# A change to a kernel

A Trainium2 kernel in raw Bass. Each change is traced through the code before it is run; then its result is given, and at the end why.

## The kernel

This version passes the check below. Parts that the changes do not touch are left out, as marked.

~~~python
import math
from contextlib import ExitStack
import concourse.bass as bass
from concourse import mybir
F32 = mybir.dt.float32
BF16 = mybir.dt.bfloat16
I32 = mybir.dt.int32
U32 = mybir.dt.uint32
ALU = mybir.AluOpType
ACT = mybir.ActivationFunctionType
AX = mybir.AxisListType.X
P = 128
NB, S = 2, 1024
N = NB * S
NT = N // P
QT = S // P
C = 512
NC = N // C
TPC = C // P
NH, HD = 16, 4
VD = 2 * HD + 1
NG = NB * 8
GB = 3
RH = 32
# ... lines 25 to 30 stand in the diff
OUT_POS = 5
CREDIT = 3
STEPS = 16
MAX_PER_STEP = (3, 2, 2, 2, 3, 2, 2, 2, 3, 2, 2, 2, 3, 2, 0, 0)
OUT_STEP = 2
E0, F0 = 8, 512
E1, F1 = 16, 176
# ... lines 38 to 40 left out
CP = -(-CAP // CR)
# ... lines 42 to 46 left out
R_B1A, R_B1B, R_BB, R_BQKV = 0, 4 * E0, 8 * E0, 8 * E0 + 4
R_GB = R_BQKV + 3
R_LNW, R_SUBLN = R_GB + 6, R_GB + 7
R_N = R_SUBLN + 1
# ... lines 51 to 54 left out
def program(nc, ctx, a, out):
    def sb(name, shape, dt=F32):
        return ctx.enter_context(nc.sbuf_tensor(name, shape, dt))
    def sem(name):
        return ctx.enter_context(nc.semaphore(name))
    ident = sb("ident", [P, P])
# ... lines 61 to 66 stand in the diff
    zeros = XS[:].rearrange("p t d -> p (t d)")[:, N - 2 * N // 4:N]
    XT = sb("XT", [P, N])
# ... lines 69 to 76 stand in the diff
    lams = sb("lams", [P, 8])
    gfac = sb("gfac", [P, 1])
    VR = sb("VR", [R_N, P])
    VC = sb("VC", [P, R_N])
    wo = sb("wo", [P, P])
    wg0 = sb("wg0", [P, E0])
    bg0 = sb("bg0", [P, E0])
    b2 = sb("b2", [E0, P])
    rev0 = sb("rev0", [P, E0])
# ... lines 86 to 90 left out
    rw = sb("rw", [P, E1])
    rbb = sb("rbb", [P, E1])
# ... lines 93 to 100 left out
    with ExitStack() as first:
        def sa(name, shape, dt=F32):
            return first.enter_context(nc.sbuf_tensor(name, shape, dt))
        wq2 = sa("wq2", [P, 4, P])
        cosT = sa("cosT", [P, S])
        sinT = sa("sinT", [P, S])
        ra = sa("ra", [P, 2, C])
        rb = sa("rb", [P, 2, C])
        parts = sa("parts", [P, 2, 3, N], BF16)
        ones_rows = sa("ones_rows", [NG * 4, 2, S], BF16)
        KM = [sa(f"KM{u}", [P, 4, S], BF16) for u in range(GB)]
        QG = [sa(f"QG{u}", [P, S], BF16) for u in range(GB)]
        Q2 = [sa(f"Q2{u}", [P, S], BF16) for u in range(GB)]
        VG = [sa(f"VG{u}", [P, QT, 2, VD]) for u in range(GB)]
        V = sa("V", [P, QT, NB * NH, VD])
        E = [sa(f"E{u}", [P, 4, C]) for u in range(3)]
        mx = [sa(f"mx{u}", [P, QT, 4]) for u in range(GB)]
        TM = sa("TM", [P, QT, 4, RH], BF16)
# ... lines 119 to 124 stand in the diff
    Lb = sb("Lb", [P, NT, E1])
    oh = sb("oh", [P, 2, NT, E1])
    top = sb("top", [P, 8, NT])
    WE = sb("WE", [P, NT, E0])
    WET = sb("WET", [E0, N])
# ... lines 130 to 134 left out
    gs = sb("gs", [P, 2, C])
    G = sb("G", [P, 2, 4, C])
    HT = sb("HT", [P, NB, S + 3])
    QF = sb("QF", [P, N])
    KF = sb("KF", [P, N])
    VF = sb("VF", [P, N])
    X0 = sb("X0", [P, NT, P])
    cwm = sb("cwm", [P, 4, P])
    cwt = sb("cwt", [P, 4, P])
    w3t = sb("w3t", [P, 3, P])
    wbt = sb("wbt", [P, 4, P])
# ... lines 146 to 160 left out
    XE = VF[:, 0:EB * CR * RW].rearrange("p (b r w) -> p b r w", b=EB, r=CR)
# ... lines 162 to 164 left out
    HS = sb("HS", [FT, 2, C])
    H = sb("H", [FT, 2, 2, C])
    YE = KF[:, 0:EB * CR * P].rearrange("p (b r d) -> p b r d", b=EB, r=CR)
    YG = G[:].rearrange("p u f c -> p (u f c)").rearrange("p (t k d) -> p t k d", k=2, d=P)
    SM = [ctx.enter_context(nc.psum_tensor(f"SM{i}", [P, 2 * C], F32)) for i in range(2)]
    ST = [ctx.enter_context(nc.psum_tensor(f"ST{i}", [P, C], F32)) for i in range(3)]
    PV = ctx.enter_context(nc.psum_tensor("PVp", [P, C], F32))
    BK = [SM[0][:, 0:C], SM[0][:, C:2 * C], SM[1][:, 0:C], SM[1][:, C:2 * C],
          ST[0][:, :], ST[1][:, :], ST[2][:, :], PV[:, :]]
    qrows = nc.dram_tensor("qrows", [NG, 4, RH, S], BF16, kind="Internal").ap()
    krows = nc.dram_tensor("krows", [NG, 4, RH, S], BF16, kind="Internal").ap()
    xslots = nc.dram_tensor("xslots", [SLOTS, RW], F32, kind="Internal").ap()
    orows = nc.dram_tensor("orows", [2 * N, P], F32, kind="Internal").ap()
    in_x, in_w, in_tab, in_v, in_ffn, in_mix, in_moe = (sem(n) for n in (
        "in_x", "in_w", "in_tab", "in_v", "in_ffn", "in_mix", "in_moe"))
    const_set = sem("const_set")
# ... lines 181 to 192 left out
    s_ready, s_taken = sem("s_ready"), sem("s_taken")
# ... lines 194 to 197 left out
    var_ready, std_ready = sem("var_ready"), sem("std_ready")
    tok_ready = sem("tok_ready")
    tr_ready, tr_taken = sem("tr_ready"), sem("tr_taken")
    mo_ready, mo_taken = sem("mo_ready"), sem("mo_taken")
    fm_ready = sem("fm_ready")
    r0_ready, r0_exp, we_ready = sem("r0_ready"), sem("r0_exp"), sem("we_ready")
# ... lines 204 to 211 left out
    up_ready, gelu_done = sem("up_ready"), sem("gelu_done")
    lg_ready, prob_exp, prob_sub = sem("lg_ready"), sem("prob_exp"), sem("prob_sub")
# ... lines 214 to 221 left out
    qkv_ready, qkv_taken, pool_done = sem("qkv_ready"), sem("qkv_taken"), sem("pool_done")
# ... lines 223 to 225 left out
    result_ready, stored = sem("result_ready"), sem("stored")
# ... lines 227 to 234 left out
    def use(g, pos):
        return 33 + 34 * g + pos
    @block.sync
    def _(sp):
# ... lines 239 to 241 left out
        sp.dma_start(ident[:], a["ident"]).then_inc(in_x, 16)
# ... lines 243 to 248 left out
        sp.dma_start(VR[R_SUBLN:R_SUBLN + 1, :].rearrange("o (h d) -> o h d", h=NH),
                     a["subln_g"].partition_broadcast(NH).unsqueeze(0)).then_inc(in_v, 16)
        for r, n in ((R_B1A, "b1a"), (R_B1B, "b1b")):
            sp.dma_start(VR[r:r + 4 * E0, :], a[n].rearrange("e (f p) -> (e f) p", p=P)).then_inc(in_v, 16)
        sp.dma_start(VR[R_BB:R_BB + 4, :], a["bb"].rearrange("(f p) -> f p", p=P)).then_inc(in_v, 16)
        for r, n in ((R_BQKV, "bq"), (R_BQKV + 1, "bk"), (R_BQKV + 2, "bv"), (R_GB, "ln_conv_g"),
                     (R_GB + 1, "ln_conv_b"), (R_GB + 2, "ln_attn_g"), (R_GB + 3, "ln_attn_b"),
                     (R_GB + 4, "ln_boom_g"), (R_GB + 5, "ln_boom_b"), (R_LNW, "ln_w")):
            sp.dma_start(VR[r:r + 1, :], a[n].unsqueeze(0)).then_inc(in_v, 16)
        sp.wait_ge(const_set, 2)
        for rws, dst in ((2, qrows), (0, krows)):
# ... lines 260 to 262 left out
            else:
                sp.dma_start(dst.rearrange("g a r t -> (g a) r t")[:, 0:2, :], ones_rows[:]).then_inc(pads_stored, 16)
# ... lines 265 to 287 left out
        sp.dma_start(wg0[:], a["Wg"]).then_inc(in_ffn, 16)
        sp.dma_start(bg0[:], a["bg"].partition_broadcast(P)).then_inc(in_ffn, 16)
        sp.dma_start(rev0[:], a["rev0"].partition_broadcast(P)).then_inc(in_ffn, 16)
        sp.dma_start(b2[:], a["b2"]).then_inc(in_ffn, 16)
# ... lines 292 to 298 left out
        sp.dma_start(rw[:], a["router_w"]).then_inc(in_moe, 16)
        sp.dma_start(rowid[:], a["rowid"]).then_inc(in_moe, 16)
        for dst, n in ((rbb[:], "router_b"), (rev1[:], "rev1"), (base1[:], "base1"), (seg[:], "seg")):
            sp.dma_start(dst, a[n].partition_broadcast(P)).then_inc(in_moe, 16)
# ... lines 303 to 306 left out
        sp.dma_start(xslots.rearrange("(e p r) d -> p e (r d)", e=E1, p=P),
                     empty.unsqueeze(1).to_broadcast([P, E1, CR * RW])).then_inc(zeroed, 16)
# ... lines 309 to 312 left out
        sp.wait_ge(pv_step, (NG - GB) * STEPS + CREDIT)
        load_group(0, NG - 1)
        sp.wait_ge(tok_ready, NC)
# ... lines 316 to 354 left out
        for t in range(0, NT, 4):
            sp.wait_ge(result_ready, t // 4 + 1)
            sp.dma_start(ov[:, t:t + 4, :], XS[:, t:t + 4, :]).then_inc(stored, 16)
        sp.wait_ge(stored, 16 * NT // 4)
    @block.gpsimd
    def _(pool):
# ... lines 361 to 364 left out
        pool.memset(V[:, :, :, 2 * HD:VD], 1.0).then_inc(const_set, 1)
        pool.wait_ge(const_set, 2)
# ... lines 367 to 377 left out
        pool.wait_ge(pv_step, (NG - GB) * STEPS + CREDIT)
        pool.tensor_copy(VG[0][:], V[:, :, 2 * (NG - 1):2 * NG, :]).then_inc(vg_ready, 1)
# ... lines 380 to 394 left out
        with pool.Fori(0, E1 // EB) as i:
            for b in range(EB):
                pool.wait_ge(ye_taken, i * EB + (b + 3))
                pool.sem_inc(rows_weighed, 1)
                for r in range(CR):
                    pool.indirect_dma_start(
                        orows[:, :], bass.IndirectOffsetOnAxis(ap=oid[0:CP, b, r:r + 1].bitcast(U32), axis=0),
                        YE[0:CP, b, r, :], None, bounds_check=2 * N - 1, oob_is_err=False).then_inc(y_scattered[b], 16)
    @block.tensor
    def _(pe):
        pe.wait_ge(const_set, 2)
# ... lines 406 to 411 left out
        pe.transpose(BK[7][:, 0:R_N], VR[:], ident[0:R_N, 0:R_N]).then_inc(vec_ready, 1)
# ... lines 413 to 415 left out
        pe.sem_inc(pv_step, CREDIT)
# ... lines 417 to 431 left out
        def max_scores(v, k, pos, g):
            qt, aa = divmod(k, 4)
            slot = (1 + pos) % 2
            pe.wait_ge(s_taken, use(g, pos) + 1)
# ... lines 436 to 439 left out
        def max_rows(g, pos):
            slot = (1 + pos) % 2
            pe.wait_ge(tm_ready, g + 2)
            pe.wait_ge(s_taken, use(g, pos) + 1)
# ... lines 444 to 447 left out
        def turn_outputs(g, pos, phase):
            slot = (1 + pos) % 2
            pe.wait_ge(pv_evac, 2 * g + 1)
            pe.wait_ge(s_taken, use(phase, pos) + 1)
# ... lines 452 to 454 left out
        def group(g, u, round_, last):
# ... lines 456 to 460 left out
            def scores(s, aa):
                half, kt = divmod(s, QT)
                pe.wait_ge(exp_done, g * (4 * STEPS) + (4 * s + aa + 1))
                if s == 0 and aa == 0:
                    pe.wait_ge(s_taken, use(g, 0) + 2)
                pe.matmul(ST[(u + s + aa) % 3][:], KM[u][:, aa, P * kt:P * (kt + 1)],
                          Q2[u][:, C * half:C * (half + 1)], start=True, stop=True).then_inc(st_ready, 1)
            def outputs(s):
                half, kt = divmod(s, QT)
# ... lines 470 to 474 left out
                for aa in range(4):
                    ins = pe.matmul(PV[RH * aa:RH * aa + VD, :], VG[u][:, kt, aa // 2, :],
                                    E[(u + s) % 3][:, aa, :], start=(kt == 0), stop=(kt == QT - 1))
# ... lines 478 to 500 left out
        for k in range(4 * QT):
            max_scores(0, k, k - 33 + 34, -1)
        max_rows(-1, 4 * QT + 1)
        with pe.Fori(0, (NG - 1) // GB) as i:
            for u in range(GB):
# ... lines 506 to 530 stand in the diff
                ins = pe.transpose(BK[c][0:E0, P * k:P * (k + 1)], WE[:, TPC * c + k, :], ident[:])
            ins.then_inc(wet_ready, 1)
        for c in range(NC):
            pe.wait_ge(wet_taken, c + 1)
            for k in range(TPC):
                t = TPC * c + k
                ins = pe.matmul(BK[4 + c][:, P * k:P * (k + 1)], WET[:, P * t:P * (t + 1)], b2[:], start=True, stop=True)
            ins.then_inc(mo_ready, 1)
        pe.wait_ge(mo_taken, 2 * NC)
        pe.sem_inc(y_ready, 2)
        with pe.Fori(0, E0 // 2) as i:
            def up0(u, c, f):
                j = 16 * u + 4 * c + f
                pe.wait_ge(g_done, i * 32 + (j + 1))
                for y, w in ((0, w1a), (1, w1b)):
                    ins = pe.matmul(BK[2 * (j % 2) + y], w[:, u, P * f:P * (f + 1)], XT[:, C * c:C * (c + 1)],
                                    start=True, stop=True)
                ins.then_inc(ab_ready, 1)
            def down0(n):
# ... lines 550 to 552 left out
                for k in range(TPC):
# ... lines 554 to 566 left out
        pe.wait_ge(cwm_ready, 1)
        for bank, src, n in ((4, cwm, 4), (5, w3, 3), (6, wb, 4), (7, wu, 4)):
            if bank < 6:
                pe.wait_ge(acc_done, 32 + 5)
# ... lines 571 to 580 stand in the diff
                    lo = P * (t % QT) + tap
# ... lines 582 to 621 stand in the diff
                ins = pe.matmul(BK[2 * (j_parity(j)) + y][0:FT, 0:n], w(y), x, start=True, stop=True)
            ins.then_inc(gu_ready, 1)
        def shared_down(c):
            pe.wait_ge(h_done, 2 * c + 4)
            pe.wait_ge(shared_taken, c + 1)
            for k in range(TPC):
# ... lines 628 to 637 left out
        for c in range(NC):
            for f in range(2):
                up1(2 * c + f, XT[:, C * c:C * (c + 1)], C, lambda y, f=f: swg[:, y, FT * f:FT * (f + 1)])
# ... lines 641 to 643 left out
        def turn1(b, loads, e):
            pe.wait_ge(slots_loaded[b], loads)
            pe.wait_ge(xe_taken, e + 1)
            for r in range(CR):
                ins = pe.transpose(BK[6 + b % 2][:, CP * r:CP * (r + 1)], XE[0:CP, b, r, 0:P], ident[0:CP, 0:CP])
# ... lines 649 to 682 left out
    def _(act):
        chain = Chain(act, act_step)
        for c in range(NC):
            act.wait_ge(xT_ready, c + 1)
            act.copy(XT[:, C * c:C * (c + 1)], BK[c]).then_inc(xT_copied, 1)
        act.wait_ge(vec_ready, 1)
        act.copy(VC[:], BK[7][:, 0:R_N]).then_inc(vec_copied, 1)
        act.wait_ge(const_set, 2)
        act.wait_ge(lam_sum, 1)
        act.activation(lams[:, 2:4], lams[:, 0:2], ACT.Exp).then_inc(lam_exp, 1)
        for c in range(NC):
            act.wait_ge(v_ready, c + 1)
            b, kt = c // 2, TPC * (c % 2)
            act.copy(V[:, kt:kt + TPC, NH * b:NH * (b + 1), 0:2 * HD],
                     BK[2 * c].rearrange("p (k h d) -> p k h d", k=TPC, h=NH)).then_inc(v_copied, 1)
        act.wait_ge(zeroed, 16)
        act.sem_inc(exp_done, CREDIT)
        def evacuate(g, half):
            act.wait_ge(pv_step, g * STEPS + (QT * (half + 1) + CREDIT))
            act.copy(PVs[:, C * half:C * (half + 1)], PV[:]).then_inc(pv_evac, 1)
        def group(g, u, last):
            for s in range(STEPS):
# ... lines 705 to 711 left out
                if s == QT:
                    act.wait_ge(s_ready, g * 34 + (33 + OUT_POS + 1) if not last else use(NG - 1, 0) + 1)
                    evacuate(g, 0)
        with act.Fori(0, (NG - 1) // GB) as i:
            for u in range(GB):
# ... lines 717 to 750 stand in the diff
            act.wait_ge(wet_ready, c + 1)
            act.copy(WET[:, C * c:C * (c + 1)], BK[c][0:E0, :]).then_inc(wet_taken, 1)
        with act.Fori(0, E0 // 2) as i:
            for u in range(2):
                act.wait_ge(wec_ready, 2 * i + (u + 1))
                for c in range(NC):
                    for f in range(4):
                        j = 16 * u + 4 * c + f
                        act.wait_ge(ab_ready, i * 32 + (j + 1))
                        act.activation(gs[:, j % 2, :], BK[2 * (j % 2)], ACT.Silu,
                                       bias=B1c[:, u, f:f + 1]).then_inc(silu_done, 1)
        act.wait_ge(tw_ready, 4)
# ... lines 763 to 780 stand in the diff
            for f in range(4):
# ... lines 782 to 789 stand in the diff
        act.activation(Lb[:], La[:], ACT.Exp).then_inc(prob_exp, 1)
        for k in range(2):
            ins = act.copy(XI[:, :, k, 0:P], X[:])
        ins.then_inc(xi_ready, 1)
# ... lines 794 to 800 left out
        def weigh1(b, uses, e):
            act.wait_ge(ye_ready, e + 1)
            act.wait_ge(y_scattered[b], uses * (16 * CR) + 16)
            for r in range(CR):
                ins = act.activation(YE[0:CP, b, r, :], BK[4 + b % 2][0:CP, P * r:P * (r + 1)], ACT.Copy,
                                     scale=slotw[0:CP, b, r:r + 1])
# ... lines 807 to 809 left out
            for u in range(EB):
                silu1(i * EB + (u + 1))
                weigh1(u, i, i * EB + u)
        for e in range(E1 - EB + 1, E1):
# ... lines 814 to 820 stand in the diff
        dve.memset(KM[0][:], 0.0)
        dve.memset(PVs[:], 0.0)
        chain(dve.memset(XS[:], 0.0))
# ... lines 824 to 830 stand in the diff
        for w in range(2):
            src = wqkv[:, w, :].rearrange("p (g a d) -> p g a d", g=8, a=4)
            dst = wq2[:, 2 * w, :].rearrange("p (a g d) -> p g a d", a=4, g=8)
            swp = wq2[:, 2 * w + 1, :].rearrange("p (a g d) -> p g a d", a=4, g=8)
            scale = HD ** -0.5 if w == 0 else 1.0
            dve.tensor_scalar(dst, src, scale, None, ALU.mult)
            s5 = src.rearrange("p g a (h t) -> p g a h t", t=2)
            d5 = swp.rearrange("p g a (h t) -> p g a h t", t=2)
            for t in range(2):
                for aa in range(4):
                    ins = dve.tensor_scalar(d5[:, :, aa, :, t], s5[:, :, aa, :, 1 - t], scale, None, ALU.mult)
# ... lines 842 to 844 left out
        for j in range(2):
            dve.tensor_tensor(lamp[:, j, :], lamv[:, 2 * j, :], lamv[:, 2 * j + 1, :], ALU.mult)
        chain(dve.tensor_scalar(gfac[:], VC[:, R_SUBLN:R_SUBLN + 1], 1.0 - LAMBDA_INIT, None, ALU.mult))
        dve.reduce_sum(lams[:, 0:2], lamp[:], AX).then_inc(lam_sum, 1)
        dve.tensor_scalar(wo[:], wqkv[:, 3, :], gfac[:], None, ALU.mult)
        dve.wait_ge(in_tab, 32)
        for j in range(2 * NC):
            c, w = divmod(j, 2)
            tab = slice(C * (c % 2), C * (c % 2 + 1))
            r, q = ra[:, j % 2, :], rb[:, j % 2, :]
            out_ = [parts[:, w, p, C * c:C * (c + 1)] for p in range(3)]
            dve.wait_ge(qk_ready, j + 1)
            dve.tensor_tensor(r, BK[2 * (j % 4)], cosT[:, tab], ALU.mult)
            ins = dve.tensor_tensor(q, BK[2 * (j % 4) + 1], sinT[:, tab], ALU.mult)
            ins.then_inc(qk_taken, 1)
            dve.wait_ge(qk_taken, j + 1)
            chain(dve.tensor_tensor(r, r, q, ALU.add))
            chain(dve.tensor_copy(out_[0], r))
            chain(dve.tensor_tensor(r, r, out_[0], ALU.subtract))
            chain(dve.tensor_copy(out_[1], r))
            dve.tensor_tensor(out_[2], r, out_[1], ALU.subtract).then_inc(parts_ready, 1)
        dve.wait_ge(lam_exp, 1)
        dve.scalar_tensor_tensor(lams[:, 4:5], lams[:, 3:4], -LAMBDA_INIT, lams[:, 2:3], ALU.add, ALU.subtract)
        dve.wait_ge(const_set, 2)
        dve.wait_ge(v_copied, NC)
        dve.sem_inc(s_taken, 2)
        def take_max(v, k, pos, g):
            qt, aa = divmod(k, 4)
            dve.wait_ge(s_ready, use(g, pos) + 1)
            dve.reduce_max(mx[v][:, qt, aa:aa + 1], SM[(1 + pos) % 2][:], AX).then_inc(s_taken, 1)
        def take_rows(g, v, pos):
            dve.wait_ge(s_taken, use(g, pos) + 2)
            dve.tensor_scalar(TM[:, :, :, 0], mx[v][:], -1.0, None, ALU.mult).then_inc(m_hi, 1)
            dve.wait_ge(m_hi, g + 2)
            dve.scalar_tensor_tensor(TM[:, :, :, 1], mx[v][:], -1.0, TM[:, :, :, 0],
                                     ALU.mult, ALU.subtract).then_inc(tm_ready, 1)
            dve.wait_ge(s_ready, use(g, pos) + 1)
            dve.tensor_tensor(Q2[v][:], SM[(1 + pos) % 2][:], QG[v][:], ALU.add).then_inc(s_taken, 1)
        def take_outputs(g, pos, phase):
            dve.wait_ge(s_ready, use(phase, pos) + 1)
            dve.tensor_copy(OT[:, :, bass.ds(g, 1), :, :].rearrange("p q g a v -> p q (g a) v"),
                            SM[(1 + pos) % 2][:].rearrange("p (q a r) -> p q a r", q=QT, a=4)[:, :, :, 0:VD])\
                .then_inc(s_taken, 1)
# ... lines 888 to 898 left out
        for k in range(4 * QT):
            take_max(0, k, k + 1, -1)
        take_rows(-1, 0, 4 * QT + 1)
        with dve.Fori(0, (NG - 1) // GB) as i:
            for u in range(GB):
# ... lines 904 to 965 stand in the diff
            return v_.unsqueeze(2).to_broadcast([P, NT, e])
        def top2(L, rev, sa_, sb_, e):
            src = L
            for k in range(2):
                chain(dve.tensor_reduce(top[:, 2 * k, :], src, AX, ALU.max))
                chain(dve.tensor_tensor(sa_, src, each(top[:, 2 * k, :], e), ALU.is_equal))
                chain(dve.tensor_tensor(sa_, sa_, row(rev), ALU.mult))
                chain(dve.tensor_reduce(top[:, 2 * k + 1, :], sa_, AX, ALU.max))
                chain(dve.tensor_tensor(oh[:, k, :, 0:e], sa_, each(top[:, 2 * k + 1, :], e), ALU.is_equal))
# ... lines 975 to 991 stand in the diff
        dve.wait_ge(r0_exp, 1)
        chain(dve.tensor_scalar(top[:, 6, :], top[:, 5, :], 1.0, None, ALU.add))
        chain(dve.reciprocal(top[:, 7, :], top[:, 6, :]))
        chain(dve.tensor_tensor(top[:, 6, :], top[:, 7, :], top[:, 5, :], ALU.mult))
# ... lines 996 to 1002 stand in the diff
            def gate0(u, c, f):
                j = 16 * u + 4 * c + f
                dve.wait_ge(silu_done, i * 32 + (j + 1))
                if f == 0:
                    dve.wait_ge(y_ready, i * 8 + (4 * u + c + 1))
                dve.scalar_tensor_tensor(G[:, c % 2, f, :], BK[2 * (j % 2) + 1], VC[:, bass.ds(8 * i + (R_B1B + 4 * u + f), 1)],
                                         gs[:, j % 2, :], ALU.add, ALU.mult).then_inc(g_done, 1)
            def sum0(n):
                u, c = divmod(n, 4)
# ... lines 1012 to 1014 left out
                for k in range(TPC):
                    t = TPC * c + k
                    ins = dve.scalar_tensor_tensor(X[:, t, :], BK[4 + n % 2][:, P * k:P * (k + 1)],
                                                   WEc[:, u, t:t + 1], X[:, t, :], ALU.mult, ALU.add)
# ... lines 1019 to 1027 left out
        dve.memset(HT[:, :, 0:3], 0.0)
        dve.memset(onesS[:], 1.0)
        dve.memset(onesb[:], 1.0)
        chain(dve.memset(cwm[:], 0.0))
        dve.wait_ge(in_mix, 16 * 9)
        for q in range(4):
# ... lines 1034 to 1047 stand in the diff
            chain(dve.tensor_tensor_scan(TMP[:, r], onesS[:], QF[:, r], 0.0, ALU.mult, ALU.add))
            chain(dve.tensor_tensor(TMP[:, r], TMP[:, r], invp[:], ALU.mult))
            chain(dve.tensor_tensor(TMP[:, r], TMP[:, r], KF[:, r], ALU.mult))
# ... lines 1051 to 1067 stand in the diff
        chain(dve.reduce_sum(top[:, 1, :], Lb[:], AX))
        chain(dve.reciprocal(top[:, 2, :], top[:, 1, :]))
        chain(dve.tensor_tensor(La[:], Lb[:], each(top[:, 2, :], E1), ALU.mult))
        top2(La[:], rev1[:], prod[:], Lb[:], E1)
        chain(dve.tensor_tensor(self_[:].rearrange("p e t -> p t e"), oh[:, 0], oh[:, 1], ALU.add))
        chain(dve.tensor_tensor_scan(cumf[:].rearrange("p e t -> p (e t)"), seg[:],
                                     self_[:].rearrange("p e t -> p (e t)"), 0.0, ALU.mult, ALU.add))
        dve.tensor_copy(selb[:], self_[:])
        dve.tensor_copy(ltrib[:], ltri[:])
        dve.tensor_tensor(cumb[:], cumf[:], self_[:], ALU.subtract).then_inc(sel_ready, 1)
        chain(dve.tensor_tensor(top[:, 4, :], top[:, 0, :], top[:, 2, :], ALU.add))
        chain(dve.tensor_scalar(top[:, 4, :], top[:, 4, :], 1e-9, None, ALU.add))
        chain(dve.reciprocal(top[:, 5, :], top[:, 4, :]))
        dve.tensor_tensor(XI[:, :, 0, P], top[:, 0, :], top[:, 5, :], ALU.mult)
        dve.tensor_tensor(XI[:, :, 1, P], top[:, 2, :], top[:, 5, :], ALU.mult)
        dve.tensor_copy(XI[:, :, :, P + 1], rowid[:])
        dve.sem_inc(h_done, 2)
# ... lines 1085 to 1087 left out
        chain(dve.tensor_tensor(posx[:, 0], pos, row(base1[:]), ALU.add))
        chain(dve.scalar_tensor_tensor(posx[:, 0], posx[:, 1], float(FAR), posx[:, 0], ALU.mult, ALU.add))
        for k in range(2):
            chain(dve.tensor_tensor(prod[:], posx[:, 0], oh[:, k], ALU.mult))
            chain(dve.reduce_sum(fidx[:, k, :], prod[:], AX))
        dve.tensor_copy(idx[:].rearrange("p t k -> p k t"), fidx[:]).then_inc(idx_ready, 1)
        def gate_shared(c, f):
# ... lines 1095 to 1098 left out
            dve.tensor_tensor(H[:, c % 2, f, :], HS[:, f, :], BK[2 * f + 1][0:FT, :], ALU.mult).then_inc(h_done, 1)
        def shared_out(c):
            dve.wait_ge(shared_ready, c + 1)
            dve.tensor_tensor(XS[:, TPC * c:TPC * (c + 1), :], BK[4 + c % 2].rearrange("p (k d) -> p k d", d=P),
                              XS[:, TPC * c:TPC * (c + 1), :], ALU.add).then_inc(shared_taken, 1)
        dve.sem_inc(shared_taken, 2)
        chain(dve.tensor_scalar(XS[:], X[:], 2.0, None, ALU.mult))
# ... lines 1106 to 1114 left out
        def gate1(b, uses, e):
# ... lines 1116 to 1118 left out
            for f in range(2):
# ... lines 1120 to 1122 left out
                dve.tensor_tensor(H[:, b % 2, f, 0:CAPN], HS[:, f, 0:CAPN], BK[2 * f + 1][0:FT, 0:CAPN],
                                  ALU.mult).then_inc(h_done, 1)
# ... lines 1125 to 1128 left out
            for u in range(EB):
                b, e = (u + 1) % EB, i * EB + (u + 1)
                take_tokens1((b + 1) % EB, e + 1)
                gate1(b, i if u + 1 < EB else i + 1, e)
        for e in range(E1 - EB + 1, E1):
# ... lines 1134 to 1146 stand in the diff
    "subln_g": "L0_attn_subln_g", "ln_w": "L0_ffn_ln_w", "Wg": "L0_ffn_Wg", "bg": "L0_ffn_bg",
    "W1a": "L0_ffn_W1a", "b1a": "L0_ffn_b1a", "W1b": "L0_ffn_W1b", "b1b": "L0_ffn_b1b", "W2": "L0_ffn_W2",
    "b2": "L0_ffn_b2", "ln_attn_g": "L1_attn_ln_attn_g", "ln_attn_b": "L1_attn_ln_attn_b", "mWq": "L1_attn_Wq",
    "bq": "L1_attn_bq", "mWk": "L1_attn_Wk", "bk": "L1_attn_bk", "mWv": "L1_attn_Wv", "bv": "L1_attn_bv",
    "ln_conv_g": "L1_attn_ln_conv_g", "ln_conv_b": "L1_attn_ln_conv_b", "conv_w": "L1_attn_conv_w",
# ... lines 1152 to 1157 left out
def _constants(np):
    f = np.float32
    d = np.arange(P) % HD
    freq = f(1.0) / f(0.0001) ** (f(2.0) * np.arange(HD // 2, dtype=f) / f(HD))
    angle = np.arange(S, dtype=f)[None, :] * freq[d // 2][:, None]
    sign = np.where(d % 2 == 0, f(-1.0), f(1.0))[:, None]
    return {
        "ident": np.eye(P, dtype=f),
        "cos": np.cos(angle.astype(np.float64)).astype(f),
        "sin": np.sin(angle.astype(np.float64)).astype(f) * sign,
        "rev0": np.arange(E0, 0, -1).astype(f),
# ... lines 1169 to 1191 left out
~~~

## The check

Each version is built for the chip and then run in the instruction-level simulator with its race detector on. The run must end, and the outputs must be finite and agree with the reference within bounds. A version can fail by a data race, a semaphore race, a deadlock, NaN or inf, wrong values, a read of memory that it has not written, or a refusal by the build. The simulator fills memory that was never written with NaN and refuses most reads of bytes that still belong to an earlier tile. The race detector takes semaphore waits and drains, with what follows from them, as order. Queue order serves between TensorE's matmuls and transposes, except in the row-tile case below; on another engine it does not order a compute instruction's write after an earlier compute instruction's read, whatever the distance. It also counts as data races, when nothing orders them, two engines on one PSUM bank and 32-partition quadrant, reads included; two matmuls from different row tiles of one tiling mode into one bank and quadrant; and two Pool instructions in which different Q7 cores both read or both write the same 16 partitions, the cores being counted from each operand's start partition. A wait on an engine's compute instruction covers its earlier compute instructions. Most reads of SBUF or PSUM bytes last written under another tensor's name are refused, padding included.

## Change 1, to the kernel above

~~~diff
--- before.py
+++ after.py
@@ -25,6 +25,7 @@
 PAIRS_Q = (0, 0, 0, 1, 1, 2)
 PAIRS_K = (0, 1, 2, 0, 1, 0)
 EPS = 1e-5
+SEQ_ORDER = (0, 2, 1, 3)
 LAMBDA_INIT = 0.8 - 0.6 * math.exp(-0.3 * 12)
 FAR = 1 << 20
 EPS_FFN = 1.1920928955078125e-07
@@ -61,6 +62,7 @@
     identb = sb("identb", [P, P], BF16)
     eps5 = sb("eps5", [P, 1])
     epsf = sb("epsf", [P, 1])
+    eps55 = sb("eps55", [P, 1])
     X = sb("X", [P, NT, P])
     XS = sb("XS", [P, NT, P])
     empty = XS[:].rearrange("p t d -> p (t d)")[:, 0:CR * RW]
@@ -69,8 +71,8 @@
     TMP = sb("TMP", [P, N])
     stats = sb("stats", [P, NT, 6])
     mv = sb("mv", [P, NT, 2])
-    std = sb("std", [P, NT])
-    rstd = sb("rstd", [P, NT])
+    std = sb("std", [P, 2, NT])
+    rstd = sb("rstd", [P, 2, NT])
     wqkv = sb("wqkv", [P, 4, P])
     lamv = sb("lamv", [P, 4, HD])
     lamp = sb("lamp", [P, 2, HD])
@@ -119,6 +121,7 @@
         PVs = sa("PVs", [P, S])
         OT = sa("OT", [P, QT, NG + 1, 4, VD])
         rden = sa("rden", [P, QT * NG * 4])
+        ssq = sa("ssq", [P, QT * NG * 2])
         NRM = parts[:].rearrange("p w t n -> p (w t n)").bitcast(F32)[:, 0:QT * NG * 4 * 2 * HD]
     L0 = sb("L0", [P, NT, E0])
     La = sb("La", [P, NT, E1])
@@ -506,25 +509,35 @@
                 group(i * GB + u, u, i, False)
         group(NG - 1, 0, None, True)
         turn_outputs(NG, 1, NG - 1)
-        def turn(r, tile, bank0=0):
-            for c in range(NC):
-                pe.wait_ge(tok_ready, NC * r + c + 1)
-                for k in range(TPC):
-                    ins = pe.transpose(BK[bank0 + c][:, P * k:P * (k + 1)], tile(TPC * c + k), ident[:])
-                ins.then_inc(tr_ready, 1)
-        turn(0, lambda t: TMP[:, P * (2 * (t % QT) + t // QT):P * (2 * (t % QT) + t // QT + 1)])
-        for c in range(NC):
-            pe.wait_ge(fm_ready, c + 1)
+        def turn(r, n, c, tile, bank):
+            pe.wait_ge(tok_ready, NC * r + n + 1)
+            for k in range(TPC):
+                ins = pe.transpose(BK[bank][:, P * k:P * (k + 1)], tile(TPC * c + k), ident[:])
+            ins.then_inc(tr_ready, 1)
+        def project(n):
+            pe.wait_ge(fm_ready, n + 1)
+            c = SEQ_ORDER[n]
             for k in range(TPC):
                 t = TPC * c + k
                 ins = pe.matmul(BK[4 + c][:, P * k:P * (k + 1)], XT[:, P * t:P * (t + 1)], wo[:], start=True, stop=True)
             ins.then_inc(mo_ready, 1)
-        turn(1, lambda t: XS[:, t, :])
+        for n, c in enumerate(SEQ_ORDER):
+            turn(0, n, c, lambda t: TMP[:, P * (2 * (t % QT) + t // QT):P * (2 * (t % QT) + t // QT + 1)], c)
+            if n:
+                project(n - 1)
+        project(NC - 1)
+        def route0(n):
+            pe.wait_ge(fm_ready, NC + n + 1)
+            for k in range(TPC):
+                t = TPC * SEQ_ORDER[n] + k
+                ins = pe.matmul(BK[4][:, E0 * t:E0 * (t + 1)], XT[:, P * t:P * (t + 1)], wg0[:], start=True, stop=True)
+            ins.then_inc(r0_ready, 1)
         pe.wait_ge(in_ffn, 16 * 4)
-        pe.wait_ge(fm_ready, 2 * NC)
-        for t in range(NT):
-            ins = pe.matmul(BK[4][:, E0 * t:E0 * (t + 1)], XT[:, P * t:P * (t + 1)], wg0[:], start=True, stop=True)
-        ins.then_inc(r0_ready, 1)
+        for n, c in enumerate(SEQ_ORDER):
+            turn(1, n, c, lambda t: XS[:, t, :], c)
+            if n:
+                route0(n - 1)
+        route0(NC - 1)
         pe.wait_ge(we_ready, 1)
         for c in range(NC):
             for k in range(TPC):
@@ -571,10 +584,9 @@
             for j in range(n):
                 ins = pe.transpose(BK[bank][:, P * j:P * (j + 1)], src[:, j, :], ident[:])
             ins.then_inc(tw_ready, 1)
-        turn(2, lambda t: XS[:, t, :])
         pe.wait_ge(tw_taken, 4)
-        pe.wait_ge(fm_ready, 3 * NC)
-        for c in range(NC):
+        def conv(c):
+            pe.wait_ge(fm_ready, 2 * NC + c + 1)
             for k in range(TPC):
                 t = TPC * c + k
                 for tap in range(4):
@@ -582,40 +594,69 @@
                     ins = pe.matmul(BK[4 + c][:, P * k:P * (k + 1)], HT[:, t // QT, lo:lo + P], cwt[:, tap, :],
                                     start=(tap == 0), stop=(tap == 3))
             ins.then_inc(mo_ready, 1)
-        turn(3, lambda t: XS[:, t, :])
-        for j in range(3 * NC):
-            c, w = divmod(j, 3)
+        for c in range(NC):
+            turn(2, c, c, lambda t: XS[:, t, :], c)
+            if c:
+                conv(c - 1)
+        conv(NC - 1)
+        def qkv(c):
             pe.wait_ge(fm_ready, 3 * NC + c + 1)
-            if j >= 4:
-                pe.wait_ge(qkv_taken, j - 3)
-            else:
-                pe.wait_ge(mo_taken, 2 * NC + j + 1)
-            pe.matmul(BK[4 + j % 4], w3t[:, w, :], XT[:, C * c:C * (c + 1)], start=True, stop=True).then_inc(qkv_ready, 1)
+            for w in range(3):
+                j = 3 * c + w
+                if j >= 4:
+                    pe.wait_ge(qkv_taken, j - 3)
+                else:
+                    pe.wait_ge(mo_taken, 2 * NC + j + 1)
+                pe.matmul(BK[4 + j % 4], w3t[:, w, :], XT[:, C * c:C * (c + 1)], start=True, stop=True)\
+                    .then_inc(qkv_ready, 1)
+        for c in range(NC):
+            turn(3, c, c, lambda t: XS[:, t, :], c)
+            if c:
+                qkv(c - 1)
+        qkv(NC - 1)
         for c in range(NC):
             pe.wait_ge(pool_done, c // 2 + 1)
             for k in range(TPC):
                 t = TPC * c + k
                 ins = pe.transpose(BK[c][:, P * k:P * (k + 1)], QF[:, P * t:P * (t + 1)], ident[:])
             ins.then_inc(mo_ready, 1)
-        turn(4, lambda t: XS[:, t, :], 4)
-        for c in range(NC):
-            pe.wait_ge(fm_ready, 5 * NC)
-            for f in range(4):
-                j = 4 * c + f
-                pe.wait_ge(gelu_done, max(j - 3, 0))
-                pe.matmul(BK[j % 4], wbt[:, f, :], XT[:, C * c:C * (c + 1)], start=True, stop=True).then_inc(up_ready, 1)
+        def boom_up(c, f):
+            j = 4 * c + f
+            pe.wait_ge(fm_ready, 4 * NC + c + 1)
+            if j >= 4:
+                pe.wait_ge(gelu_done, j - 3)
+            else:
+                pe.wait_ge(mo_taken, 3 * NC + j + 1)
+            pe.matmul(BK[j % 4], wbt[:, f, :], XT[:, C * c:C * (c + 1)], start=True, stop=True).then_inc(up_ready, 1)
+        def boom_down(c):
             pe.wait_ge(gelu_done, 4 * c + 4)
             for k in range(TPC):
                 for f in range(4):
                     ins = pe.matmul(BK[4 + c][:, P * k:P * (k + 1)], G[:, c % 2, f, P * k:P * (k + 1)], wut[:, f, :],
                                     start=(f == 0), stop=(f == 3))
             ins.then_inc(mo_ready, 1)
-        turn(5, lambda t: X[:, t, :])
+        for c in range(NC):
+            turn(4, c, c, lambda t: XS[:, t, :], 4 + c)
+            if c >= 2:
+                boom_up(0, 2 * c - 4)
+                boom_up(0, 2 * c - 3)
+        for c in range(1, NC):
+            for f in range(4):
+                boom_up(c, f)
+            boom_down(c - 1)
+        boom_down(NC - 1)
+        def route1(c):
+            pe.wait_ge(fm_ready, 5 * NC + c + 1)
+            for k in range(TPC):
+                t = TPC * c + k
+                ins = pe.matmul(BK[4][:, E1 * t:E1 * (t + 1)], XT[:, P * t:P * (t + 1)], rw[:], start=True, stop=True)
+            ins.then_inc(lg_ready, 1)
         pe.wait_ge(in_moe, 16 * 10)
-        pe.wait_ge(fm_ready, 6 * NC)
-        for t in range(NT):
-            ins = pe.matmul(BK[6][:, E1 * t:E1 * (t + 1)], XT[:, P * t:P * (t + 1)], rw[:], start=True, stop=True)
-        ins.then_inc(lg_ready, 1)
+        for c in range(NC):
+            turn(5, c, c, lambda t: X[:, t, :], c)
+            if c:
+                route1(c - 1)
+        route1(NC - 1)
         def up1(j, x, n, w):
             pe.wait_ge(h_done, j + 1)
             for y in range(2):
@@ -717,34 +758,43 @@
                 group(i * GB + u, u, False)
         group(NG - 1, 0, True)
         evacuate(NG - 1, 1)
-        def turned(r, dst, scale=None, shift=None, bank0=0):
-            for c in range(NC):
-                act.wait_ge(tr_ready, NC * r + c + 1)
-                if scale is None:
-                    ins = act.copy(dst(c), BK[bank0 + c])
-                elif shift is None:
-                    ins = act.activation(dst(c), BK[bank0 + c], ACT.Copy, scale=scale)
-                else:
-                    ins = act.activation(dst(c), BK[bank0 + c], ACT.Identity, scale=scale, bias=shift)
-                ins.then_inc(fm_ready, 1)
+        def turned(r, n, c, dst, scale=None, shift=None, bank0=0):
+            act.wait_ge(tr_ready, NC * r + n + 1)
+            if scale is None:
+                ins = act.copy(dst(c), BK[bank0 + c])
+            elif shift is None:
+                ins = act.activation(dst(c), BK[bank0 + c], ACT.Copy, scale=scale)
+            else:
+                ins = act.activation(dst(c), BK[bank0 + c], ACT.Identity, scale=scale, bias=shift)
+            ins.then_inc(fm_ready, 1)
         def xt(c):
             return XT[:, C * c:C * (c + 1)]
-        calls = [0]
-        def deviation(src, eps):
+        calls = [1]
+        def deviation(c, second=None):
             calls[0] += 1
             act.wait_ge(var_ready, calls[0])
-            act.activation(std_of[calls[0]], src, ACT.Sqrt, bias=eps).then_inc(std_ready, 1)
-        std_of = {n: std[:] for n in range(1, 20)}
-        std_of[1] = rden[:, 0:NT * NH]
-        calls[0] = 1
+            t = slice(TPC * c, TPC * (c + 1))
+            if second is not None:
+                e, bias = second
+                act.activation(std[:, 1, t], mv[:, t, 1], ACT.Sqrt, bias=bias, scale=1.0 + e)
+            act.activation(std[:, 0, t], mv[:, t, 1], ACT.Sqrt, bias=eps5[:]).then_inc(std_ready, 1)
+        def norm_stage(r, order, dst, scale=None, shift=None, bank0=0, second=None, after=None):
+            for n, c in enumerate(order):
+                deviation(c, second)
+                if n:
+                    turned(r, n - 1, order[n - 1], dst, scale, shift, bank0)
+                if n >= 2 and after is not None:
+                    after(n - 2)
+            turned(r, NC - 1, order[NC - 1], dst, scale, shift, bank0)
+            if after is not None:
+                after(NC - 2)
+                after(NC - 1)
         act.wait_ge(var_ready, 1)
-        act.activation(rden[:, 0:NT * NH], rden[:, NT * NH:2 * NT * NH], ACT.Sqrt, bias=eps5[:],
+        act.activation(rden[:, 0:NT * NH], ssq[:], ACT.Sqrt, bias=eps5[:],
                        scale=1.0 / (2 * HD)).then_inc(std_ready, 1)
-        turned(0, xt)
-        deviation(mv[:, :, 1], eps5[:])
-        deviation(top[:, 0, :], epsf[:])
-        act.wait_ge(in_ffn, 16 * 4)
-        turned(1, xt, VC[:, R_LNW:R_LNW + 1])
+        for n, c in enumerate(SEQ_ORDER):
+            turned(0, n, c, xt)
+        norm_stage(1, SEQ_ORDER, xt, VC[:, R_LNW:R_LNW + 1], second=(EPS_FFN, epsf[:]))
         act.wait_ge(top_diff, 1)
         act.activation(top[:, 5, :], top[:, 4, :], ACT.Exp).then_inc(r0_exp, 1)
         for c in range(NC):
@@ -763,18 +813,17 @@
         for bank, dst, n in ((4, cwt, 4), (5, w3t, 3), (6, wbt, 4), (7, wut, 4)):
             act.copy(dst[:].rearrange("p j d -> p (j d)"), BK[bank][:, 0:P * n]).then_inc(tw_taken, 1)
         act.wait_ge(in_mix, 16 * 9)
-        deviation(mv[:, :, 1], eps5[:])
-        deviation(mv[:, :, 1], eps5[:])
-        turned(2, lambda c: HT[:, c // 2, 3 + C * (c % 2):3 + C * (c % 2 + 1)], VC[:, R_GB + 0:R_GB + 1], VC[:, R_GB + 1:R_GB + 2])
-        deviation(mv[:, :, 1], eps5[:])
-        turned(3, xt, VC[:, R_GB + 2:R_GB + 3], VC[:, R_GB + 3:R_GB + 4])
-        for j in range(3 * NC):
-            c, w = divmod(j, 3)
-            act.wait_ge(qkv_ready, j + 1)
-            act.activation((QF, KF, VF)[w][:, C * c:C * (c + 1)], BK[4 + j % 4], ACT.Identity,
-                           bias=VC[:, R_BQKV + w:R_BQKV + w + 1]).then_inc(qkv_taken, 1)
-        deviation(mv[:, :, 1], eps5[:])
-        turned(4, xt, VC[:, R_GB + 4:R_GB + 5], VC[:, R_GB + 5:R_GB + 6], 4)
+        chunks = range(NC)
+        norm_stage(2, chunks, lambda c: HT[:, c // 2, 3 + C * (c % 2):3 + C * (c % 2 + 1)],
+                   VC[:, R_GB + 0:R_GB + 1], VC[:, R_GB + 1:R_GB + 2], second=(EPS, eps55[:]))
+        def take_qkv(c):
+            for w in range(3):
+                j = 3 * c + w
+                act.wait_ge(qkv_ready, j + 1)
+                act.activation((QF, KF, VF)[w][:, C * c:C * (c + 1)], BK[4 + j % 4], ACT.Identity,
+                               bias=VC[:, R_BQKV + w:R_BQKV + w + 1]).then_inc(qkv_taken, 1)
+        norm_stage(3, chunks, xt, VC[:, R_GB + 2:R_GB + 3], VC[:, R_GB + 3:R_GB + 4], after=take_qkv)
+        norm_stage(4, chunks, xt, VC[:, R_GB + 4:R_GB + 5], VC[:, R_GB + 5:R_GB + 6], 4)
         for c in range(NC):
             if c >= 2:
                 act.wait_ge(mo_ready, 4 * NC + c - 1)
@@ -782,8 +831,7 @@
                 j = 4 * c + f
                 act.wait_ge(up_ready, j + 1)
                 act.activation(G[:, c % 2, f, :], BK[j % 4], ACT.Gelu, bias=VC[:, R_BB + f:R_BB + f + 1]).then_inc(gelu_done, 1)
-        deviation(mv[:, :, 1], eps5[:])
-        turned(5, xt)
+        norm_stage(5, chunks, xt)
         act.sem_inc(xe_taken, 2)
         act.sem_inc(ye_taken, 2)
         act.wait_ge(prob_sub, 1)
@@ -814,7 +862,8 @@
             silu1(e)
             weigh1((e - 1) % EB, (e - 1) // EB, e - 1)
         weigh1(EB - 1, E1 // EB - 1, E1 - 1)
-        deviation(mv[:, :, 1], eps5[:])
+        for c in range(NC):
+            deviation(c)
     @block.vector
     def _(dve):
         chain = Chain(dve, dve_step)
@@ -824,7 +873,8 @@
         dve.memset(empty.rearrange("p (r w) -> p r w", r=CR)[:, :, P + 1], float(FAR))
         dve.memset(PV[:], 0.0)
         dve.memset(eps5[:], EPS)
-        dve.memset(epsf[:], EPS_FFN).then_inc(const_set, 1)
+        dve.memset(eps55[:], EPS * EPS)
+        dve.memset(epsf[:], EPS_FFN * EPS).then_inc(const_set, 1)
         dve.wait_ge(in_w, 16 * 4)
         dve.wait_ge(in_x, 16 * 5)
         dve.tensor_copy(identb[:], ident[:])
@@ -904,62 +954,71 @@
                 dve.wait_ge(kq_loaded[(u + 1) % GB], 80 * (i + (1 if (u + 1) % GB else 2)))
                 group(i * GB + u, u)
         take_outputs(NG - 1, 0, NG - 1)
+        def weigh_heads(lo, hi):
+            o = OT[:, :, 1 + lo:1 + hi, :, :].rearrange("p q g a v -> p q (g a) v")
+            rv = rden[:].rearrange("p (q m) -> p q m", q=QT)[:, :, 4 * lo:4 * hi]
+            chain(dve.reciprocal(rv, o[:, :, :, 2 * HD]))
+            r2 = rv.rearrange("p q (m s) -> p q m s", s=2)[:, :, :, 1]
+            chain(dve.tensor_scalar(r2, r2, lams[:, 4:5], None, ALU.mult))
+            nr = NRM.rearrange("p (q m d) -> p q m d", q=QT, d=8)[:, :, 4 * lo:4 * hi, :]
+            chain(dve.tensor_tensor(nr, o[:, :, :, 0:2 * HD],
+                                    rv.unsqueeze(3).to_broadcast([P, QT, 4 * (hi - lo), 8]), ALU.mult))
+            n2 = nr.rearrange("p q (m s) d -> p q m s d", s=2)
+            A = TMP[:].rearrange("p (q m d) -> p q m d", q=QT, d=8)[:, :, 2 * lo:2 * hi, :]
+            chain(dve.tensor_tensor(A, n2[:, :, :, 0, :], n2[:, :, :, 1, :], ALU.add))
+            chain(dve.tensor_tensor(n2[:, :, :, 0, :], A, A, ALU.mult))
+            return dve.reduce_sum(ssq[:].rearrange("p (q m) -> p q m", q=QT)[:, :, 2 * lo:2 * hi],
+                                  n2[:, :, :, 0, :], AX)
+        dve.wait_ge(s_taken, use(NG - 1, 0) + 3)
+        weigh_heads(0, NG - 1)
         take_outputs(NG, 1, NG - 1)
         dve.wait_ge(s_taken, use(NG - 1, 1) + 3)
-        och = OT[:, :, 1:NG + 1, :, :]
-        rv = rden[:].rearrange("p (q m) -> p q m", q=QT)
-        chain(dve.reciprocal(rv, och.rearrange("p q g a v -> p q (g a) v")[:, :, :, 2 * HD]))
-        r2 = rden[:].rearrange("p (m s) -> p m s", s=2)[:, :, 1]
-        chain(dve.tensor_scalar(r2, r2, lams[:, 4:5], None, ALU.mult))
-        for qt in range(QT):
-            n = NG * 4
-            ins = dve.tensor_tensor(
-                NRM[:, n * 8 * qt:n * 8 * (qt + 1)].rearrange("p (m d) -> p m d", d=8),
-                OT[:, qt, 1:NG + 1, :, :].rearrange("p g a v -> p (g a) v")[:, :, 0:2 * HD],
-                rden[:, n * qt:n * (qt + 1)].unsqueeze(2).to_broadcast([P, n, 8]), ALU.mult)
-        chain(ins)
-        n2 = NRM.rearrange("p (m s d) -> p m s d", s=2, d=8)
-        A = TMP[:].rearrange("p (m d) -> p m d", d=8)
-        chain(dve.tensor_tensor(A, n2[:, :, 0, :], n2[:, :, 1, :], ALU.add))
-        sq = NRM[:, 0:N].rearrange("p (m d) -> p m d", d=8)
-        chain(dve.tensor_tensor(sq, A, A, ALU.mult))
-        dve.reduce_sum(rden[:, NT * NH:2 * NT * NH], sq, AX).then_inc(var_ready, 1)
+        weigh_heads(NG - 1, NG).then_inc(var_ready, 1)
         dve.wait_ge(std_ready, 1)
         rms = rden[:, NT * NH:2 * NT * NH]
         chain(dve.reciprocal(rms, rden[:, 0:NT * NH]))
-        chain(dve.tensor_tensor(A, A, rms.unsqueeze(2).to_broadcast([P, NT * NH, 8]), ALU.mult))
-        dve.sem_inc(tok_ready, NC)
-        calls = [1]
-        def norm_stats(src, rms=None):
-            for t in range(NT):
-                ins = dve.bn_stats(stats[:, t, :], src[:, t, :])
-            chain(ins)
-            for t in range(NT):
-                ins = dve.bn_aggr(mv[:, t, :], stats[:, t, :])
-            calls[0] += 1
-            if rms is None:
+        for h in range(2):
+            m = slice(NT * NH // 2 * h, NT * NH // 2 * (h + 1))
+            A = TMP[:].rearrange("p (m d) -> p m d", d=8)[:, m, :]
+            chain(dve.tensor_tensor(A, A, rms[:, m].unsqueeze(2).to_broadcast([P, NT * NH // 2, 8]), ALU.mult))
+            dve.sem_inc(tok_ready, 2)
+        norms = [1]
+        def tiles(c):
+            return range(TPC * c, TPC * (c + 1))
+        def norm(src, outs, order, prepare=None, double=False):
+            def begin(c):
+                if prepare is not None:
+                    prepare(c)
+                for t in tiles(c):
+                    ins = dve.bn_stats(stats[:, t, :], src[:, t, :])
+                chain(ins)
+                for t in tiles(c):
+                    ins = dve.bn_aggr(mv[:, t, :], stats[:, t, :])
                 ins.then_inc(var_ready, 1)
-            else:
-                chain(ins)
-                chain(dve.tensor_tensor(rms, mv[:, :, 0], mv[:, :, 0], ALU.mult))
-                dve.tensor_tensor(rms, rms, mv[:, :, 1], ALU.add).then_inc(var_ready, 1)
-            dve.wait_ge(std_ready, calls[0])
-            chain(dve.reciprocal(rstd[:], std[:]))
-        def normalise(dst, src, signal=None):
-            for t in range(NT):
-                ins = dve.tensor_scalar(dst[:, t, :], src[:, t, :], mv[:, t, 0:1], rstd[:, t:t + 1],
-                                        ALU.subtract, ALU.mult)
-                if signal is not None and t % TPC == TPC - 1:
-                    ins.then_inc(signal, 1)
-            if signal is None:
-                chain(ins)
-        def add_out(dst, src, m, bank0=4):
-            for c in range(NC):
-                dve.wait_ge(mo_ready, m * NC + c + 1)
-                ins = dve.tensor_tensor(dst[:, TPC * c:TPC * (c + 1), :], BK[bank0 + c].rearrange("p (k d) -> p k d", d=P),
-                                        src[:, TPC * c:TPC * (c + 1), :], ALU.add)
-                ins.then_inc(mo_taken, 1)
-            dve.wait_ge(mo_taken, (m + 1) * NC)
+            def finish(c):
+                norms[0] += 1
+                dve.wait_ge(std_ready, norms[0])
+                ts = slice(TPC * c, TPC * (c + 1))
+                w = 2 if double else 1
+                chain(dve.reciprocal(rstd[:, 0:w, ts], std[:, 0:w, ts]))
+                for dst, which, signal in outs:
+                    for t in tiles(c):
+                        ins = dve.tensor_scalar(dst[:, t, :], src[:, t, :], mv[:, t, 0:1], rstd[:, which, t:t + 1],
+                                                ALU.subtract, ALU.mult)
+                    if signal is None:
+                        chain(ins)
+                    else:
+                        ins.then_inc(signal, 1)
+            for n, c in enumerate(order):
+                begin(c)
+                if n:
+                    finish(order[n - 1])
+            finish(order[NC - 1])
+        def add_chunk(dst, src, n, c, bank):
+            dve.wait_ge(mo_ready, n + 1)
+            dve.tensor_tensor(dst[:, TPC * c:TPC * (c + 1), :], BK[bank].rearrange("p (k d) -> p k d", d=P),
+                              src[:, TPC * c:TPC * (c + 1), :], ALU.add).then_inc(mo_taken, 1)
+            dve.wait_ge(mo_taken, n + 1)
         def row(v_, n=NT):
             return v_.unsqueeze(1).to_broadcast([P, n, v_.shape[-1]])
         def each(v_, e):
@@ -975,17 +1034,11 @@
                 if k == 0:
                     chain(dve.scalar_tensor_tensor(sb_, oh[:, 0, :, 0:e], -3.0e38, L, ALU.mult, ALU.add))
                     src = sb_
-        add_out(X, X, 0)
-        norm_stats(X)
-        normalise(X, X)
         for b in range(EB):
             dve.wait_ge(y_scattered[b], 16)
-        norm_stats(X, top[:, 0, :])
-        for t in range(NT):
-            ins = dve.tensor_scalar(XS[:, t, :], X[:, t, :], rstd[:, t:t + 1], None, ALU.mult)
-            if t % TPC == TPC - 1:
-                ins.then_inc(tok_ready, 1)
-        dve.wait_ge(r0_ready, 1)
+        norm(X, [(XS, 1, tok_ready), (X, 0, None)], SEQ_ORDER,
+             lambda c: add_chunk(X, X, SEQ_ORDER.index(c), c, 4 + c), True)
+        dve.wait_ge(r0_ready, NC)
         chain(dve.tensor_tensor(L0[:], BK[4][:, 0:NT * E0].rearrange("p (t e) -> p t e", e=E0), row(bg0[:]), ALU.add))
         top2(L0[:], rev0[:], La[:, :, 0:E0], Lb[:, :, 0:E0], E0)
         dve.tensor_tensor(top[:, 4, :], top[:, 2, :], top[:, 0, :], ALU.subtract).then_inc(top_diff, 1)
@@ -996,7 +1049,8 @@
         dve.tensor_tensor(La[:, :, 0:E0], oh[:, 0, :, 0:E0], each(top[:, 7, :], E0), ALU.mult)
         chain(dve.tensor_tensor(Lb[:, :, 0:E0], oh[:, 1, :, 0:E0], each(top[:, 6, :], E0), ALU.mult))
         dve.tensor_tensor(WE[:], La[:, :, 0:E0], Lb[:, :, 0:E0], ALU.add).then_inc(we_ready, 1)
-        add_out(X, X, 1)
+        for c in range(NC):
+            add_chunk(X, X, NC + c, c, 4 + c)
         dve.sem_inc(g_done, 2)
         dve.sem_inc(acc_done, 5)
         with dve.Fori(0, E0 // 2) as i:
@@ -1034,14 +1088,9 @@
             r = slice(32 * q, 32 * (q + 1))
             ins = dve.tensor_copy(cwm[r, :, r], cw[r, :, :].rearrange("p i t -> p t i"))
         ins.then_inc(cwm_ready, 1)
-        norm_stats(X)
-        normalise(X, X)
-        norm_stats(X)
-        normalise(XS, X, tok_ready)
+        norm(X, [(XS, 1, tok_ready), (X, 0, None)], range(NC), None, True)
         chain(dve.tensor_tensor(X0[:], X[:], row(rows[:, 0, :]), ALU.add))
-        add_out(X0, X0, 2)
-        norm_stats(X0)
-        normalise(XS, X0, tok_ready)
+        norm(X0, [(XS, 0, tok_ready)], range(NC), lambda c: add_chunk(X0, X0, 2 * NC + c, c, 4 + c))
         for b in range(NB):
             r = slice(S * b, S * (b + 1))
             dve.wait_ge(qkv_taken, 6 * (b + 1))
@@ -1051,17 +1100,13 @@
             chain(dve.tensor_tensor_scan(QF[:, r], onesS[:], TMP[:, r], 0.0, ALU.mult, ALU.add))
             chain(dve.tensor_tensor(QF[:, r], QF[:, r], invp[:], ALU.mult))
             dve.tensor_tensor(QF[:, r], QF[:, r], VF[:, r], ALU.mult).then_inc(pool_done, 1)
-        add_out(X0, X0, 3, 0)
-        norm_stats(X0)
-        normalise(XS, X0, tok_ready)
+        norm(X0, [(XS, 0, tok_ready)], range(NC), lambda c: add_chunk(X0, X0, 3 * NC + c, c, c))
         chain(dve.tensor_tensor(X[:], X[:], X0[:], ALU.add))
         chain(dve.tensor_tensor(X[:], X[:], row(rows[:, 1, :]), ALU.add))
-        add_out(X, X, 4)
-        norm_stats(X)
-        normalise(X, X, tok_ready)
+        norm(X, [(X, 0, tok_ready)], range(NC), lambda c: add_chunk(X, X, 4 * NC + c, c, 4 + c))
         dve.wait_ge(in_moe, 16 * 10)
-        dve.wait_ge(lg_ready, 1)
-        chain(dve.tensor_tensor(La[:], BK[6][:, 0:NT * E1].rearrange("p (t e) -> p t e", e=E1), row(rbb[:]), ALU.add))
+        dve.wait_ge(lg_ready, NC)
+        chain(dve.tensor_tensor(La[:], BK[4][:, 0:NT * E1].rearrange("p (t e) -> p t e", e=E1), row(rbb[:]), ALU.add))
         chain(dve.tensor_reduce(top[:, 0, :], La[:], AX, ALU.max))
         dve.tensor_tensor(La[:], La[:], each(top[:, 0, :], E1), ALU.subtract).then_inc(prob_sub, 1)
         dve.wait_ge(prob_exp, 1)
@@ -1134,13 +1179,12 @@
             if e + 1 < E1:
                 take_tokens1((e + 1) % EB, e + 1)
             gate1(e % EB, e // EB, e)
-        for c in range(NC):
+        def add_rows(c):
             dve.wait_ge(yg_loaded[c], 16)
             t = slice(TPC * c, TPC * (c + 1))
             for k in range(2):
                 chain(dve.tensor_tensor(XS[:, t, :], YG[:, t, k, :], XS[:, t, :], ALU.add))
-        norm_stats(XS)
-        normalise(XS, XS, result_ready)
+        norm(XS, [(XS, 0, result_ready)], range(NC), add_rows)
 _NAMES = {
     "x": "L0_attn_x", "Wq": "L0_attn_Wq", "Wk": "L0_attn_Wk", "Wv": "L0_attn_Wv", "Wo": "L0_attn_Wo",
     "lq1": "L0_attn_lambda_q1", "lk1": "L0_attn_lambda_k1", "lq2": "L0_attn_lambda_q2", "lk2": "L0_attn_lambda_k2",
~~~

### Trace

1. The diff, in its order:
   - Constants: `SEQ_ORDER` and SBUF `eps55` are added. `std` and `rstd` grow to [P, 2, NT], and `ssq` [P, 256] joins the first pool. This is about 1.2 KiB per partition.
   - PE: `turn` is issued per chunk and interleaved with `project`, `route0`, `conv`, `qkv`, `boom_up` and `route1`. Banks are BK[0..7]; semaphores include tok_ready, tr_ready, fm_ready, mo_ready, mo_taken, r0_ready, lg_ready, qkv_taken, gelu_done.
   - ACT: `turned`, `deviation` and `norm_stage` work per chunk. A second `Sqrt` goes into `std[:, 1, t]`. var_ready and std_ready are counted per chunk.
   - DVE constants: `epsf` becomes EPS_FFN*EPS and `eps55` is EPS*EPS.
   - DVE tail of attention: `weigh_heads(0, 15)` runs before the last take, and `weigh_heads(15, 16)` after it. tok_ready rises 2 + 2.
   - DVE norms: `norm` replaces `norm_stats`/`normalise`, with a fused form writing XS and X. Router logits move from BK[6] to BK[4].

2. `weigh_heads`. `take_outputs(NG - 1, 0, NG - 1)` writes OT slot 15, and the wait `use(NG - 1, 0) + 3` covers it with the 2 credits. Slots 1..15 are then read, and slot 16 after the second wait. Shapes for lo=0, hi=15 are: o [P, 8, 60, 9], rv [P, 8, 60], nr [P, 8, 60, 8], ssq part [P, 8, 30]. The first `reduce_sum` has no wait of its own. Does a following write touch what it reads? The second call writes m 60:64 of rden and NRM, 30:32 of TMP and ssq. These are disjoint, so nothing conflicts. ACT reads all of ssq after var_ready 1, which is on the last reduce and covers the earlier one. ssq is fully written under its own name.

3. Are three free dims legal for the DVE operands here? The Trainium skill's DVE scalar operand page calls the two-tensor layout three 3-D patterns; its SBUF page has the partitions counted apart in the instruction. Each operand has at most q, m, d, so the patterns fit.

4. `tok_ready` by halves. Half h=0 finishes TMP columns 0..1023, blocks 0..7. PE chunk 0 takes blocks 0, 2, 4, 6 and chunk 2 takes 1, 3, 5, 7. These are the first two of `SEQ_ORDER = (0, 2, 1, 3)`. Chunks 1 and 3 take blocks 8..15 after the second increment. The `chain` precedes each `sem_inc`, so the data is finished.

5. PSUM in stages 0 and 1. `route0(0)` writes BK[4] at t 0..3, and DVE reads BK[4] for chunk 0 in `add_chunk`. route0(0) waits fm_ready 5, which needs tr_ready 5, then tok_ready 5, raised in `finish(0)` after that add was waited on with mo_taken. Later adds read BK[6], BK[5], BK[7], while route0 stays in BK[4]. DVE reads the logits only after `wait_ge(r0_ready, NC)`. No conflict arises, and each matmul there is its own group.

6. Counts and deadlock. DVE issues begin(0), begin(1), finish(0), begin(2), finish(1), begin(3), finish(2), finish(3). var_ready runs 2..5 in the first norm, and ACT's `calls` starts at 1 and waits 2..5. `norms` waits std_ready 2..5. ACT's deviation(1) needs only begin(1), which DVE issues before it waits in finish(0). ACT's turned for chunk 0 follows and needs finish(0). The order closes.

7. Stage 3 with qkv. `qkv(0)` has j=0..2 and waits mo_taken up to 2*NC+3, given by begin(2). It is issued after turn(3, 1), which needs finish(1), itself after begin(2). j=4 waits qkv_taken 1, given by `take_qkv(0)`, which ACT reaches after turned for chunk 1. The last, j=11, waits qkv_taken 8, given within take_qkv(2). No cycle.

8. `conv(c)` reads HT with `lo` up to 3*P+3 for the first chunk, ending at column 514. ACT has written 3..514 by fm_ready 2*NC+1. Chunks 1 and 3 reach back three columns into an earlier one. Covered.

9. Boom. `boom_up(0, f)` waits mo_taken 3*NC+f+1, so DVE has left BK[f]. `boom_down(c)` writes BK[4+c] after fm_ready for that chunk. For c=2, ACT waits mo_ready 4*NC+1 before reusing G[0]; boom_down(0) gives it and was issued before boom_up(2, ·). route1(0) into BK[4] follows finish(0) of the last norm, hence DVE's read of BK[4]. All closed.

10. The values. Two norms in a row give the deviation product sqrt(var*(1+e) + EPS*e). The code has `scale=1.0 + e` and biases EPS*EPS or EPS_FFN*EPS. The mean after the first norm is 0, so the RMS form also matches.

11. The fused output list: `[(XS, 1, tok_ready), (X, 0, None)]` with source X. Traced for chunk 0 in `finish(0)`:
    - `chain(dve.reciprocal(...))` is waited on.
    - Four `tensor_scalar` write XS[:, 0..3, :] and read X[:, 0..3, :]. The last takes the branch `ins.then_inc(signal, 1)` and DVE does not wait on it.
    - Four `tensor_scalar` write X[:, 0..3, :], reading the same bytes in place. Only after them comes `chain(ins)`.

    Is there anything between the XS reads of X and the writes to X? The loop `for dst, which, signal in outs` has no wait on tok_ready or dve_step between its passes. The reciprocal's wait lies before the XS reads, so it does not cover them. The Trainium skill's Vector engine page warns that its DRAIN is not a data fence for same-engine dependencies. The check itself states that on an engine other than TensorE queue order does not order a write after an earlier read, whatever the distance. X[:, 0, :] is therefore read by the first XS instruction and written four instructions later with no order.

12. Did the removed code avoid this? It ran `normalise(X, X)` with a closing chain, then made XS from X. The next writer of X, `add_out(X, X, 1)`, came after `wait_ge(r0_ready, 1)`, which follows from tok_ready. In the mixer the next writers of X also came after later waits. The removed waits did order the reads. The pattern recurs for chunks 2, 1, 3 and again in the stage-2 norm. The single-output norms do not have it: `(X, 0, tok_ready)` updates X within one instruction.

13. Weighing. Hang, bank conflict and value suspicions closed on printed lines. The unordered DVE read and write of X in the first fused `finish` holds on every schedule and is met in the first norm after attention. The forecast is a data race on X between the XS-producing `tensor_scalar` and the in-place `tensor_scalar` of the same tile.

Verdict before the run: it fails with a data race (chance of passing: 7 in 100).

### Result

The version passed the check.

## Why change 1 passed

A near version deadlocked:

~~~text
DeadlockException: Deadlock detected!
simulate(): machine quiescent with 45 timeline(s) still parked — deadlock:
  core 0 I-3412: parked on SemWait { wait: SyncWait { sync_type: semaphore, id: 196, ant_name: Some("qkv_taken"), wait_mode: sem_ge_imm, wait_value: Some(1), wait_reg: None }, receive_overhead_ns: 29 }
  core 0 I-386: parked on SemWait { wait: SyncWait { sync_type: semaphore, id: 173, ant_name: Some("scattered"), wait_mode: sem_ge_imm, wait_value: Some(512), wait_reg: None }, receive_overhead_ns: 0 }
[cut]
~~~

From that version to this one:

~~~diff
--- before.py
+++ after.py
@@ -779,10 +779,15 @@
                 act.activation(std[:, 1, t], mv[:, t, 1], ACT.Sqrt, bias=bias, scale=1.0 + e)
             act.activation(std[:, 0, t], mv[:, t, 1], ACT.Sqrt, bias=eps5[:]).then_inc(std_ready, 1)
-        def norm_stage(r, order, dst, scale=None, shift=None, bank0=0, second=None):
+        def norm_stage(r, order, dst, scale=None, shift=None, bank0=0, second=None, after=None):
             for n, c in enumerate(order):
                 deviation(c, second)
                 if n:
                     turned(r, n - 1, order[n - 1], dst, scale, shift, bank0)
+                if n >= 2 and after is not None:
+                    after(n - 2)
             turned(r, NC - 1, order[NC - 1], dst, scale, shift, bank0)
+            if after is not None:
+                after(NC - 2)
+                after(NC - 1)
         act.wait_ge(var_ready, 1)
         act.activation(rden[:, 0:NT * NH], ssq[:], ACT.Sqrt, bias=eps5[:],
@@ -812,10 +817,11 @@
         norm_stage(2, chunks, lambda c: HT[:, c // 2, 3 + C * (c % 2):3 + C * (c % 2 + 1)],
                    VC[:, R_GB + 0:R_GB + 1], VC[:, R_GB + 1:R_GB + 2], second=(EPS, eps55[:]))
-        norm_stage(3, chunks, xt, VC[:, R_GB + 2:R_GB + 3], VC[:, R_GB + 3:R_GB + 4])
-        for j in range(3 * NC):
-            c, w = divmod(j, 3)
-            act.wait_ge(qkv_ready, j + 1)
-            act.activation((QF, KF, VF)[w][:, C * c:C * (c + 1)], BK[4 + j % 4], ACT.Identity,
-                           bias=VC[:, R_BQKV + w:R_BQKV + w + 1]).then_inc(qkv_taken, 1)
+        def take_qkv(c):
+            for w in range(3):
+                j = 3 * c + w
+                act.wait_ge(qkv_ready, j + 1)
+                act.activation((QF, KF, VF)[w][:, C * c:C * (c + 1)], BK[4 + j % 4], ACT.Identity,
+                               bias=VC[:, R_BQKV + w:R_BQKV + w + 1]).then_inc(qkv_taken, 1)
+        norm_stage(3, chunks, xt, VC[:, R_GB + 2:R_GB + 3], VC[:, R_GB + 3:R_GB + 4], after=take_qkv)
         norm_stage(4, chunks, xt, VC[:, R_GB + 4:R_GB + 5], VC[:, R_GB + 5:R_GB + 6], 4)
         for c in range(NC):
~~~

The stage most easily broken is the interleaved query/key/value stage. PE issues `turn(3, 2)`, then `qkv(1)`, then `turn(3, 3)`. In `qkv(1)`, j = 4 runs `pe.wait_ge(qkv_taken, j - 3)`, a wait for 1.

In the near version ACT ran the whole `norm_stage(3, ...)` before any take. Its last `turned` needed `turn(3, 3)`, which PE had not issued, so `qkv_taken` stayed 0. The message shows I-3412 parked on `qkv_taken` with value 1; that this is PE at j = 4 follows from the code. The `scattered` 512 wait is likely a consequence.

Now `if n >= 2 and after is not None: after(n - 2)` runs `take_qkv(0)` at n = 2, which needs only `qkv_ready` 1 to 3, and gives `qkv_taken` 3. At n = 3 `take_qkv(1)` raises it to 6 before ACT waits for the last turn. `qkv(2)` needs at most 5. `qkv(3)` needs at most 8, from `take_qkv(2)`.

The deciding rule comes from the code: blocking waits on two in-order queues must not form a cycle. The run also reports no race on X in the fused `norm`. The check's wording on a write after an earlier read would suggest one. The message does not say what settles that pair, and the pass proves nothing about the chip.

The trace in hindsight. Step 11 went wrong, and steps 12 and 13 built on it. It took `[(XS, 1, tok_ready), (X, 0, None)]`, four reads of X followed by four in-place writes with no wait between, as a certain race. The run reports none.

The step cited the DRAIN warning, but that passage of the Trainium skill measures stale read-after-write. Here the earlier instruction reads and the later one writes, and the page also says that the next op does not start until the pipe empties, while noting that one not held starts earlier. The hazard claimed for the chip was therefore unsupported. For the checker, the stated queue-order rule favours the step's reading, and the printed code holds no wait that refutes it. The disagreement stays open, so near certainty was too much.

Step 7 found the real risk and closed it with the right numbers, though it did not name `after(n - 2)` as the line that breaks the cycle.

To carry over. When a stage is interleaved by chunk on one engine, replay its partner's queue and check that each take freeing a bank comes before the partner's wait for any turn that the first engine issues behind its own wait for that take. A measured read-after-write hazard on VectorE is no evidence for a write-after-read one.
